# A change to a kernel

A Trainium2 kernel in raw Bass. Each change is traced through the code before it is run; then its result is given, and at the end why.

## The inputs

From the reference program:

~~~python
kernel_name = 'mk_decoder_preln_d2_seqx_r8_749c0c'
~~~

The reference program's inputs, by name, type and shape:

~~~text
x: float32 [4, 256, 256]
ctx_2048: float32 [4, 256, 256]
mask_BxS2_ik0: int32 [4, 256]
L0_attn_Wq: float32 [256, 32, 64]
L0_attn_bq: float32 [32, 64]
L0_attn_Wk: float32 [256, 8, 64]
L0_attn_bk: float32 [8, 64]
L0_attn_Wv: float32 [256, 8, 64]
L0_attn_bv: float32 [8, 64]
L0_attn_Wo: float32 [32, 64, 256]
L0_attn_bo: float32 [256]
L0_attn_sinks: float32 [32]
L0_xattn_Wq: float32 [256, 256]
L0_xattn_bq: float32 [256]
L0_xattn_Wk: float32 [256, 256]
L0_xattn_bk: float32 [256]
L0_xattn_Wv: float32 [256, 256]
L0_xattn_bv: float32 [256]
L0_xattn_Wo: float32 [256, 256]
L0_xattn_bo: float32 [256]
L0_xattn_ln_gamma: float32 [256]
L0_xattn_ln_beta: float32 [256]
L0_xattn_residual_scale: float32 []
L0_ffn_router_weight: float32 [8, 256]
L0_ffn_gate_up_proj: float32 [8, 352, 256]
L0_ffn_down_proj: float32 [8, 256, 176]
L0_ffn_sh_gate_w: float32 [704, 256]
L0_ffn_sh_up_w: float32 [704, 256]
L0_ffn_sh_down_w: float32 [256, 704]
L0_ffn_shared_gate_w: float32 [1, 256]
L1_attn_wq: float32 [2048, 256]
L1_attn_bq: float32 [2048]
L1_attn_wk: float32 [2048, 256]
L1_attn_bk: float32 [2048]
L1_attn_wv: float32 [2048, 256]
L1_attn_bv: float32 [2048]
L1_attn_wo: float32 [256, 2048]
L1_attn_bo: float32 [256]
L1_attn_ln_g: float32 [256]
L1_attn_ln_b: float32 [256]
L1_xattn_Wh: float32 [2, 128, 128]
L1_xattn_wg_w: float32 [256, 256]
L1_xattn_wo_w: float32 [256, 256]
L1_xattn_gn_gamma: float32 [256]
L1_xattn_gn_beta: float32 [256]
L1_ffn_W_q: float32 [256, 128]
L1_ffn_keys: float32 [2, 64, 64]
L1_ffn_down_embed: float32 [512, 256]
L1_ffn_up_embed: float32 [512, 256]
L1_ffn_gate_w: float32 [256, 1024]
L1_ffn_up_w: float32 [256, 1024]
L1_ffn_down_w: float32 [1024, 256]
~~~

## The kernel

This version passes the check below. Parts that the changes do not touch are left out, as marked.

~~~python
from contextlib import ExitStack
import numpy as np
import concourse.bass as bass
import concourse.mybir as mybir
from concourse.alu_op_type import AluOpType as ALU
F32 = mybir.dt.float32
F32R = mybir.dt.float32r
BF16 = mybir.dt.bfloat16
U32 = mybir.dt.uint32
ACT = mybir.ActivationFunctionType
AX = mybir.AxisListType
P = 128
B, S, D = 4, 256, 256
T = B * S
NT = T // P
KD = D // P
NC = 512
NH2 = T // NC
# ... lines 19 to 47 left out
class Kernel:
# ... lines 49 to 51 left out
        self.xn = self.sb(ctx, "xn", [P, NT, D])
# ... lines 53 to 66 left out
    def fetch(self, eng, src, *groups):
        for group in groups:
            for name, shape, _ in AHEAD[group]:
                tile = self.tile[name]
                where = src[name] if name in src else src[name[:-1]][int(name[-1])]
                eng.dma_start(tile[tuple([slice(None)] * len(shape))], where).then_inc(self.arrived[group], 16)
    def wait(self, eng, group):
        eng.wait_ge(self.arrived[group], 16 * len(AHEAD[group]))
    def sb(self, ctx, name, shape, dt=F32):
        return ctx.enter_context(self.nc.sbuf_tensor("sb_" + name, shape, dt))
    def ps(self, ctx, name, n=NC):
        return ctx.enter_context(self.nc.psum_tensor(name, [P, n], F32))
    def sem(self, name):
        s = self.nc.alloc_semaphore(name=name)
        self.sems.append(s)
        return s
# ... lines 83 to 95 left out
def split_product(nc, out, a, b, start, stop, **kw):
    for i, (p, q) in enumerate(((1, 0), (0, 1), (0, 0))):
        ins = nc.tensor.matmul(out, a[p], b[q], start=start and i == 0, stop=stop and i == 2, **kw)
    return ins
HALF = NT // 2
def row_stats(nc, dve, k, src, done, turn, half):
    tiles = range(half * HALF, (half + 1) * HALF)
    for t in tiles:
        nc.vector.bn_stats(k.stats[:, t, :], src[:, t, :]).then_inc(done, 1)
    dve.wait_ge(done, (turn * 2 + half) * 2 * HALF + HALF)
    for t in tiles:
        nc.vector.bn_aggr(k.mv[:, t, :], k.stats[:, t, :]).then_inc(done, 1)
def root_ready(turn, half):
    return 1 + 2 * (turn * 2 + half + 1)
def row_scale(nc, dve, k, src, dst, rstd_ready, turn, half, out_sem):
    dve.wait_ge(rstd_ready, root_ready(turn, half))
    for t in range(half * HALF, (half + 1) * HALF):
        nc.vector.tensor_scalar(dst[:, t, :], src[:, t, :], k.mv[:, t, 0:1], k.rstd[:, t:t + 1],
                                ALU.subtract, ALU.mult).then_inc(out_sem, 1)
def row_scale_by(nc, dve, k, src, by, plus, mid, dst, done, rstd_ready, turn, half, mid_sem, count, out_sem):
    tiles = range(half * HALF, (half + 1) * HALF)
    dve.wait_ge(done, (turn * 2 + half + 1) * 2 * HALF)
    for t in tiles:
        nc.vector.scalar_tensor_tensor(out=mid[:, t, :], in0=src[:, t, :], scalar=k.mv[:, t, 0:1], in1=by(t),
                                       op0=ALU.subtract, op1=ALU.mult).then_inc(mid_sem, 1)
    dve.wait_ge(rstd_ready, root_ready(turn, half))
    for n, t in enumerate(tiles):
        dve.wait_ge(mid_sem, count + n + 1)
        nc.vector.scalar_tensor_tensor(out=dst[:, t, :], in0=mid[:, t, :], scalar=k.rstd[:, t:t + 1], in1=plus(t),
                                       op0=ALU.mult, op1=ALU.add).then_inc(out_sem, 1)
def norm_rows(nc, dve, k, src, dst, done, rstd_ready, turn, out_sem):
    for half in range(2):
        row_stats(nc, dve, k, src, done, turn, half)
    for half in range(2):
# ... lines 130 to 132 left out
def inverse_root(nc, pool, k, done, rstd_ready, turn, eps=LN_EPS, halves=range(2)):
    for half in halves:
        cols = slice(half * HALF, (half + 1) * HALF)
        pool.wait_ge(done, (turn * 2 + half + 1) * 2 * HALF)
        nc.gpsimd.tensor_scalar(k.ve[:, cols], k.mv[:, cols, 1], eps, None, ALU.add).then_inc(rstd_ready, 1)
        pool.wait_ge(rstd_ready, root_ready(turn, half) - 1)
        nc.gpsimd.tensor_tensor(k.rstd[:, cols], k.ve[:, cols], k.minus_half[:, cols], ALU.pow).then_inc(rstd_ready, 1)
# ... lines 140 to 148 left out
def attention_0(nc, k, src):
    with ExitStack() as ctx:
        sb = lambda name, shape, dt=F32: k.sb(ctx, "a0_" + name, shape, dt)
# ... lines 152 to 154 left out
        parts = lambda name, shape: [sb(f"{name}_{part}", shape, F32R) for part in ("high", "low")]
# ... lines 156 to 160 left out
        qT = [[sb(f"qT{i}{j}", [P, T]) for j in range(A0_PAIRS)] for i in range(2)]
# ... lines 162 to 176 left out
        pp = k.ps(ctx, "a0_pp")
        pS = [k.ps(ctx, f"a0_pS{i}") for i in range(2)]
# ... lines 179 to 184 left out
        sem = lambda name: k.sem("a0_" + name)
# ... lines 186 to 189 left out
        scored, maxed, probs, turnedP, PT_ready = (sem("scored"), sem("maxed"), sem("probs"),
# ... lines 191 to 236 left out
        def _(pool):
# ... lines 238 to 240 left out
            def project(G, par, c):
                pool.wait_ge(roped, G * 6 + c + 1)
                if c < 4:
                    half = c % 2
                    nc.gpsimd.tensor_tensor(qT[par][c // 2][:, half * NC:(half + 1) * NC],
                                            t1[c % 2][:, :, :].rearrange("p b s -> p (b s)"),
                                            t2[c % 2][:, :, :].rearrange("p b s -> p (b s)"),
                                            ALU.add).then_inc(chunk, 1)
                else:
                    half = c - 4
                    pool.wait_ge(chunk, G * NCH + c)
                    nc.gpsimd.tensor_tensor(kr[:, :, :], t1[c % 2][:, :, :], t2[c % 2][:, :, :],
                                            ALU.add).then_inc(kr_done, 1)
# ... lines 254 to 259 left out
            def low(counter, n, whole, part, done):
                pool.wait_ge(counter, n)
                nc.gpsimd.tensor_tensor(part[1][:, :], whole, part[0][:, :], ALU.subtract).then_inc(done, 1)
# ... lines 263 to 278 left out
        def _(act):
# ... lines 280 to 292 left out
            for j in (0, 2, 1, 3):
                act.wait_ge(turned, (j % NH2) + 1)
                high_of(nc, part_of(k.xs[0], j), turn_banks[j][:, :]).then_inc(x_high, 1)
            def exps(G, par, u):
                U = G * A0_U + u
# ... lines 298 to 300 left out
                for h in range(2):
                    out = nc.scalar.activation(Pm[u % 4][:, h, :], nS[u % 2][:, h, :], ACT.Exp,
                                               bias=nm[(u // 2) % 4][:, 2 * (u % 2) + h:2 * (u % 2) + h + 1],
                                               scale=-1.0)
                out.then_inc(probs, 1)
            def evac_PT(G, u):
                U = G * A0_U + u
# ... lines 308 to 335 left out
        def _(dve):
# ... lines 337 to 345 left out
            for t in range(NT):
                nc.vector.tensor_tensor(k.x[:, t, :], k.x[:, t, :], bo[:, :], ALU.add).then_inc(bo_in, 1)
            dve.wait_ge(bo_in, NT)
            def rope(G, par, c):
                n = c % 2
                bias = w[par][:, A0_W - A0_NB + c // 2:A0_W - A0_NB + c // 2 + 1]
# ... lines 352 to 362 left out
                nc.vector.scalar_tensor_tensor(out=t2[n][hi, :, :], in0=a[lo], scalar=bias[lo],
                                               in1=cs(sinq, lo), op0=ALU.add, op1=ALU.mult).then_inc(roped, 1)
            def values(t):
                dve.wait_ge(valued, t + 1)
                nc.vector.tensor_tensor(v[:, :, t, 0:A0_D], v_banks[t % 4][:, :].rearrange("p (g n) -> p g n", g=A0_G),
                                        bv[:, :].rearrange("p (g n) -> p g n", g=A0_G), ALU.add).then_inc(v_ready, 1)
            def sinks(G, par):
# ... lines 370 to 372 left out
                nc.vector.tensor_scalar(nsink[par][:, :], w[par][:, sink:sink + A0_R], -1.0, None,
                                        ALU.mult).then_inc(ns_ready, 1)
            def maxima(G, par, u):
                U, j = G * A0_U + u, u // 2
                k.wait(dve, "a0")
                dve.wait_ge(scored, U + 1)
# ... lines 379 to 395 left out
            def outputs(G, j):
# ... lines 397 to 399 left out
                nc.vector.tensor_tensor(den[:, 0, :], o[:, :, A0_D], es[j % 4][:, :], ALU.add).then_inc(den_ready, 1)
# ... lines 401 to 405 left out
                nc.vector.tensor_tensor(O[j % 2][:, :, :], o[:, :, 0:A0_D],
                                        den[:, 1, :].rearrange("p (h o) -> p h o", o=1).to_broadcast([P, A0_R, A0_D]),
                                        ALU.mult).then_inc(O_ready, 1)
            def add_y(G, j):
# ... lines 410 to 412 left out
                nc.vector.tensor_tensor(k.x[:, j, :], pY[:, 0:D], k.x[:, j, :], ALU.add).then_inc(added, 1)
# ... lines 414 to 447 left out
        def _(pe):
            k.wait(pe, "ident")
            turn_rows(nc, pe, k, turn_banks, xn_ready, 0, turned)
            def chunk_of(G, par, c):
# ... lines 452 to 457 left out
                for d in range(KD):
                    off = (d * A0_PAIRS * P + col) if c < 4 else (A0_NQ + d * P)
                    out = split_product(nc, pp[:, :], [g[:, off:off + P] for g in ws[par]],
                                        [x[:, d, half * NC:(half + 1) * NC] for x in k.xs],
                                        start=(d == 0), stop=(d == KD - 1))
                out.then_inc(proj, 1)
            def values_of(t):
                if t >= 4:
                    pe.wait_ge(v_ready, t - 3)
                for d in range(KD):
                    out = split_product(nc, v_banks[t % 4][:, :], [x[:, d, t * P:(t + 1) * P] for x in k.xs],
                                        [g[:, d * NC:(d + 1) * NC] for g in wvs],
                                        start=(d == 0), stop=(d == KD - 1))
                out.then_inc(valued, 1)
            def scores(G, par, u):
                U, b, qt, pair = G * A0_U + u, u // 4, (u // 2) % 2, u % 2
# ... lines 474 to 477 left out
                c = b * S + qt * P
                nc.tensor.matmul(pS[u % 2][:, :], qT[par][pair][:, c:c + P],
                                 kz[par][:, b, :, :].rearrange("p h s -> p (h s)"),
                                 start=True, stop=True).then_inc(scored, 1)
            def values_at(G, t):
                return v[:, G, t, :] if isinstance(G, int) else v[:, bass.ds(G, 1), t, :].rearrange("p g n -> p (g n)")
            def turn_P(G, u):
                U = G * A0_U + u
# ... lines 486 to 513 left out
            def project_out(G, par, j):
# ... lines 515 to 519 left out
                for c in range(2):
                    out = split_product(nc, pY[:, 0:D], [g[:, c * P:(c + 1) * P] for g in OT[j % 2]],
# ... lines 522 to 554 left out
def norm_and_turn(nc, k, ctx, tag, banks, eps=LN_EPS, split=False, whole=True):
    sem = lambda name: k.sem(f"{tag}_{name}")
    ln, rstd_ready, xn_ready, turned, xT_ready = (sem("ln"), sem("rstd_ready"), sem("xn_ready"),
                                                  sem("turned"), sem("xT_ready"))
    def on_vector(dve):
        norm_rows(nc, dve, k, k.x, k.xn, ln, rstd_ready, 0, xn_ready)
# ... lines 561 to 568 left out
    def part(tile, j):
        return tile[:, j // NH2, (j % NH2) * NC:(j % NH2 + 1) * NC]
    BY_HALF = (0, 2, 1, 3)
    def on_scalar(act):
        for j in BY_HALF:
            act.wait_ge(turned, (j % NH2) + 1)
            if whole:
                nc.scalar.copy(part(k.xT, j), banks[j][:, :]).then_inc(xT_ready, 1)
            if split:
                high_of(nc, part(k.xs[0], j), banks[j][:, :]).then_inc(high_ready, 1)
    def lows_on_vector(dve):
        for i, j in enumerate(BY_HALF):
            dve.wait_ge(high_ready, i + 1)
            low_of(nc, part(k.xs[1], j), part(k.xT, j) if whole else banks[j][:, :], part(k.xs[0], j))\
                .then_inc(low_ready, 1)
    if split:
        return on_vector, on_gpsimd, on_tensor, on_scalar, lows_on_vector, low_ready
    return on_vector, on_gpsimd, on_tensor, on_scalar, (ln, rstd_ready, xn_ready, xT_ready)
X0_H, X0_D = 16, 16
X0_HM = P // X0_D
X0_U = 2 * X0_H // 2
X0_CLIP = 50.0
def cross_attention_0(nc, k, src):
    with ExitStack() as ctx:
        sb = lambda name, shape, dt=F32: k.sb(ctx, "x0_" + name, shape, dt)
        w = k.tile["x0_w"]
        cT = k.tile["ctxT"]
        cols = k.tile["x0_cols"]
        rows = k.tile["x0_rows"]
# ... lines 598 to 613 stand in the diff
        pOT = k.ps(ctx, "x0_pOT")
        pY = [k.ps(ctx, f"x0_pY{i}") for i in range(2)]
        sem = lambda name: k.sem("x0_" + name)
        on_vector, on_gpsimd, on_tensor, on_scalar, (ln, rstd_ready, xn_ready, xT_ready) = \
# ... lines 618 to 623 stand in the diff
        rec_ready, O_ready, turnedO, OT_ready = sem("rec_ready"), sem("O_ready"), sem("turnedO"), sem("OT_ready")
        projected, shaped, scaled, dn, summed = (sem("projected"), sem("shaped"), sem("scaled"), sem("dn"),
                                                 sem("summed"))
        block = ctx.enter_context(nc.Block())
# ... lines 628 to 648 stand in the diff
            k.wait(act, "x0")
# ... lines 650 to 665 stand in the diff
                if U < B * X0_U:
                    kt = u % 2
                    act.wait_ge(clip_done, U + 1)
                    if U == 0:
                        act.wait_ge(consts, 3)
                    if U >= 6:
                        act.wait_ge(weighed, (U - 6) // 2 + 1)
                    nc.scalar.activation(PT[U % 6][:, :, :], clipped[U % 2][:, :, :], ACT.Exp,
                                         scale=keep[:, 2 * b + kt:2 * b + kt + 1],
                                         bias=drop[:, 2 * b + kt:2 * b + kt + 1]).then_inc(probs, 1)
                    if u == 4 and b + 1 < B:
                        queries_out(b + 1)
                for qt in range(2):
                    r = U - X0_U - 8 - qt
                    if r >= 0 and r % X0_U == 0:
                        j = 2 * (r // X0_U) + qt
                        act.wait_ge(turnedO, j + 1)
                        nc.scalar.copy(OT[qt][:, :, :].rearrange("p c q -> p (c q)"), pOT[:, 0:2 * P])\
                            .then_inc(OT_ready, 1)
        @block.vector
# ... lines 686 to 691 stand in the diff
            nc.vector.tensor_scalar(drop[:, :], keep[:, :], 1.0, X0_CLIP, ALU.subtract, ALU.mult).then_inc(consts, 1)
            dve.wait_ge(xn_ready, NT)
            for t in range(NT):
                nc.vector.tensor_tensor(k.x[:, t, :], k.x[:, t, :], rows[:, 3, :], ALU.add).then_inc(shaped, 1)
            def normalise(b, qt):
                j = 2 * b + qt
                dve.wait_ge(weighed, X0_H // 2 * (b + 1))
                o = pO[qt][:, 0:X0_H * (X0_D + 1)].rearrange("p (h n) -> p h n", h=X0_H)
                nc.vector.reciprocal(rec[:, qt, :], o[:, :, X0_D]).then_inc(rec_ready, 1)
                dve.wait_ge(rec_ready, j + 1)
                if b >= 1:
                    dve.wait_ge(turnedO, j - 1)
                nc.vector.tensor_tensor(O[qt][:, :, :], o[:, :, 0:X0_D],
                                        rec[:, qt, :].rearrange("p (h o) -> p h o", o=1).to_broadcast([P, X0_H, X0_D]),
                                        ALU.mult).then_inc(O_ready, 1)
            def scale_delta(b, qt):
                j = 2 * b + qt
                dve.wait_ge(projected, j + 1)
                nc.vector.tensor_tensor(delta[:, j, :], pY[qt][:, 0:D], rows[:, 1, :],
                                        ALU.add).then_inc(scaled, 1)
                dve.wait_ge(scaled, 2 * j + 1)
                nc.vector.tensor_scalar(delta[:, j, :], delta[:, j, :], rs[:, 0:1], None, ALU.mult)\
                    .then_inc(scaled, 1)
            def add_normed(half):
                dve.wait_ge(scaled, (half + 1) * NT)
                row_stats(nc, dve, k, delta, ln, 1, half)
                if half == 0:
                    dve.wait_ge(shaped, NT)
# ... lines 720 to 733 stand in the diff
                        dve.wait_ge(probs, U - 1)
                    nc.vector.tensor_scalar(clipped[U % 2][:, :, :].rearrange("p h s -> p (h s)"), pS[U % 2][:, :],
                                            X0_CLIP, -X0_CLIP, ALU.min, ALU.max).then_inc(clip_done, 1)
                for qt in range(2):
                    r = U - X0_U - 3
                    if r >= 0 and r % X0_U == 0:
                        normalise(r // X0_U, qt)
# ... lines 741 to 748 stand in the diff
            k.wait(pe, "x0")
            k.wait(pe, "ctx")
            for m in range(KD):
                for half in range(NH2):
                    for d in range(KD):
                        out = nc.tensor.matmul(front[2 * m + half][:, :], w[:, 1, d, m * P:(m + 1) * P],
                                               cT[:, d, half * NC:(half + 1) * NC], start=(d == 0), stop=(d == KD - 1))
                    out.then_inc(keyed, 1)
            for t in range(NT):
                for d in range(KD):
                    out = nc.tensor.matmul(back[t // 2][:, (t % 2) * D:(t % 2 + 1) * D], cT[:, d, t * P:(t + 1) * P],
                                           w[:, 2, d, :], start=(d == 0), stop=(d == KD - 1))
                if t % 2 == 1:
                    out.then_inc(valued, 1)
            pe.wait_ge(k_out, 4)
            on_tensor(pe)
            def project_queries(b):
# ... lines 766 to 772 stand in the diff
                                               k.xT[:, d, b * S:(b + 1) * S], start=(d == 0), stop=(d == KD - 1))
                out.then_inc(proj, 1)
# ... lines 775 to 787 stand in the diff
                if n == 0:
                    pe.wait_ge(v_out, NT)
                    pe.wait_ge(ones_set, 1)
                if pair == 0:
                    if b >= 1:
                        pe.wait_ge(O_ready, 2 * b)
                for h in range(2):
                    c0 = (2 * pair + h) * (X0_D + 1)
                    for qt in range(2):
                        for kt in range(2):
                            out = nc.tensor.matmul(pO[qt][:, c0:c0 + X0_D + 1],
                                                   PT[(2 * n + kt) % 6][:, h, qt * P:(qt + 1) * P],
                                                   v[:, 2 * b + kt, 2 * pair + h, :], start=(kt == 0), stop=(kt == 1))
                out.then_inc(weighed, 1)
            def turn_O(b, qt):
                j = 2 * b + qt
                pe.wait_ge(O_ready, j + 1)
                if j >= 1:
                    pe.wait_ge(OT_ready, j)
                for c in range(KD):
                    out = nc.tensor.transpose(pOT[:, c * P:(c + 1) * P],
                                              O[qt][:, c * X0_HM:(c + 1) * X0_HM, :].rearrange("p h n -> p (h n)"),
                                              k.tile["ident"][:, :])
                out.then_inc(turnedO, 1)
            def project_out(b, qt):
                j = 2 * b + qt
                pe.wait_ge(OT_ready, j + 1)
                if b >= 1:
                    pe.wait_ge(scaled, 2 * (j - 2) + 1)
                for c in range(KD):
                    out = nc.tensor.matmul(pY[qt][:, 0:D], OT[qt][:, c, :], w[:, 3, c, :],
# ... lines 819 to 821 left out
            for U in range(B * X0_U + 12):
                b, u = U // X0_U, U % X0_U
                if U < B * X0_U:
                    scores(U)
                    if u == 4 and b + 1 < B:
                        project_queries(b + 1)
                if U % 2 == 0 and 0 <= (U - 4) // 2 < B * X0_H // 2 and U >= 4:
                    weigh((U - 4) // 2)
                for qt in range(2):
                    r = U - X0_U - 8 - qt
                    if r >= 0 and r % X0_U == 0:
                        turn_O(r // X0_U, qt)
                    r = U - X0_U - 9 - qt
                    if r >= 0 and r % X0_U == 0:
                        project_out(r // X0_U, qt)
# ... lines 837 to 843 left out
def experts_0(nc, k, src):
    with ExitStack() as ctx:
        sb = lambda name, shape, dt=F32: k.sb(ctx, "m0_" + name, shape, dt)
# ... lines 847 to 856 left out
        combT = sb("combT", [M0_COLS, T])
        zeros = sb("zeros", [P, NC], BF16)
        gu = [k.tile[f"m0_gu{i}"] for i in range(2)]
        dn = [k.tile[f"m0_dn{i}"] for i in range(2)]
        cw = [sb(f"cw{i}", [P, T]) for i in range(2)]
        parts = lambda name, shape: [sb(f"{name}_{part}", shape, F32R) for part in ("high", "low")]
        gus = [parts(f"gu{i}", [P, 2 * D]) for i in range(2)]
        dns = [parts(f"dn{i}", [P, D]) for i in range(2)]
        sg = [sb(f"sg{i}", [P, NC]) for i in range(2)]
        hu = [sb(f"hu{h}", [P, NC]) for h in range(2)]
        hT = [sb(f"hT{h}", [P, NC]) for h in range(2)]
        hs = [parts(f"h{i}", [P, T]) for i in range(2)]
# ... lines 869 to 871 left out
        table = nc.dram_tensor("m0_table", (M0_COLS, M0_PER, T), F32, kind="Internal").ap()
        sem = lambda name: k.sem("m0_" + name)
# ... lines 874 to 889 left out
        def tiles(eng, step):
            step(0, 0)
            step(1, 1)
            with eng.Fori(0, PAIRS) as i:
# ... lines 894 to 901 left out
        def _(sp):
            sp.wait_ge(combT_ready, 2)
            spread_rows = combT[:, :].rearrange("e (o t) -> e o t", o=1).to_broadcast([M0_COLS, M0_PER, T])
# ... lines 905 to 918 left out
            def per_granule(rows, n):
                g = rows[bass.ds(n * (P // M0_GRAN), P // M0_GRAN)]
                return g.rearrange("(g o) t -> g o t", o=1).to_broadcast([P // M0_GRAN, M0_GRAN, T])
# ... lines 922 to 932 left out
        def _(act):
# ... lines 934 to 951 left out
            for h in range(2):
                act.wait_ge(turnedC, 1)
                nc.scalar.copy(combT[:, h * NC:(h + 1) * NC], acc[1 + h][0:M0_COLS, :]).then_inc(combT_ready, 1)
            def step(n, par):
# ... lines 956 to 963 left out
                for h in range(2):
                    act.wait_ge(h_ready, 2 * n + h + 1)
                    high_of(nc, hs[par][0][:, h * NC:(h + 1) * NC], hT[h][:, :]).then_inc(h_high, 1)
            tiles(act, step)
        @block.vector
        def _(dve):
# ... lines 970 to 995 left out
            nc.vector.tensor_scalar(gap[:, :, 1:2], lg[:, :, M0_E:M0_E + 1], -1.0, None, ALU.mult).then_inc(gates, 1)
# ... lines 997 to 1003 left out
            nc.vector.tensor_scalar(eg[:, :, :], eg[:, :, :], 1.0, None, ALU.add).then_inc(comb_ready, 1)
# ... lines 1005 to 1007 left out
            nc.vector.tensor_scalar(eg[:, :, 0:1], eg[:, :, 0:1], 1.0, None, ALU.subtract).then_inc(comb_ready, 1)
            dve.wait_ge(comb_ready, 6)
            nc.vector.tensor_tensor(share[:, :, 2:3], eg[:, :, 0:1], share[:, :, 0:1], ALU.mult).then_inc(comb_ready, 1)
# ... lines 1011 to 1018 left out
            nc.vector.tensor_tensor(comb[:, :, 0:M0_E], hot[:, :, 0, :], hot[:, :, 1, :], ALU.add).then_inc(comb_ready, 1)
            def times_up(n, par):
                for h in range(2):
# ... lines 1022 to 1024 left out
                    nc.vector.tensor_tensor(hu[h][:, :], sg[h][:, :], pu[h][:, :], ALU.mult).then_inc(up_done, 1)
            def times_combine(n, par):
                dve.wait_ge(cw_in[par], arrivals(n, par, 0))
                for h in range(2):
# ... lines 1029 to 1031 left out
                    nc.vector.tensor_tensor(hT[h][:, :], hu[h][:, :], cw[par][:, h * NC:(h + 1) * NC],
                                            ALU.mult).then_inc(h_ready, 1)
# ... lines 1034 to 1042 left out
            for a in range(4):
                nc.vector.tensor_tensor(k.x[:, 2 * a:2 * a + 2, :], acc[a][:, :].rearrange("p (t n) -> p t n", t=2),
                                        k.x[:, 2 * a:2 * a + 2, :], ALU.add).then_inc(added, 1)
# ... lines 1046 to 1105 left out
def attention_1(nc, k, src):
    with ExitStack() as ctx:
        sb = lambda name, shape, dt=F32: k.sb(ctx, "a1_" + name, shape, dt)
# ... lines 1109 to 1111 left out
        parts = lambda name, shape: [sb(f"{name}_{part}", shape, F32R) for part in ("high", "low")]
# ... lines 1113 to 1118 left out
        qT = [sb(f"qT{i}", [P, T]) for i in range(2)]
        kT = [sb(f"kT{i}", [P, T]) for i in range(2)]
# ... lines 1121 to 1131 left out
        pp = [k.ps(ctx, f"a1_pp{i}") for i in range(2)]
        pS = [k.ps(ctx, f"a1_pS{i}") for i in range(2)]
# ... lines 1134 to 1138 left out
        sem = lambda name: k.sem("a1_" + name)
# ... lines 1140 to 1148 left out
        scored, maxed, probs, turnedP, PT_ready = (sem("scored"), sem("maxed"), sem("probs"),
# ... lines 1150 to 1169 left out
        def arrived(eng, H, par, sems):
            if not isinstance(H, int):
                eng.wait_ge(sems[par], (H + (2 - par)) * 8 - 16)
            elif H >= 2:
                eng.wait_ge(sems[par], 16 * (H // 2))
# ... lines 1175 to 1195 left out
        def _(pool):
# ... lines 1197 to 1200 left out
            def low(counter, n, whole, part, done, by=1):
                pool.wait_ge(counter, n)
                nc.gpsimd.tensor_tensor(part[1][:, :], whole, part[0][:, :], ALU.subtract).then_inc(done, by)
            def w_low(X, par):
                low(w_high, X + 1, w[par][:, 0:2 * KD * P], ws[par], w_split)
            def project(X, par):
                for c in range(4):
                    pool.wait_ge(roped, X * 4 + (c + 1))
                    dst, half = (qT, kT)[c // 2][par], c % 2
                    nc.gpsimd.tensor_tensor(dst[:, half * NC:(half + 1) * NC],
                                            t1[c % 2][:, :, :].rearrange("p b s -> p (b s)"),
                                            t2[c % 2][:, :, :].rearrange("p b s -> p (b s)"),
                                            ALU.add).then_inc(chunk, 1)
# ... lines 1214 to 1228 left out
        def _(act):
# ... lines 1230 to 1243 left out
            for j in (0, 2, 1, 3):
                act.wait_ge(turned, (j % NH2) + 1)
                high_of(nc, part_of(k.xs[0], j), turn_banks[j][:, :]).then_inc(x_high, 1)
            def values(X, c):
# ... lines 1248 to 1251 left out
                nc.scalar.copy(v[:, :, 2 * n:2 * n + 2, 0:P],
                               pp[c % 2][:, :].rearrange("p (t h n) -> p h t n", t=2, h=2)).then_inc(v_ready, 1)
            def swap(X, par, c):
# ... lines 1255 to 1258 left out
                bias = w[par][:, A1_W - 2 + kind:A1_W - 1 + kind]
                lo, hi = slice(0, 64), slice(64, 128)
                for a, b in ((lo, hi), (hi, lo)):
                    out = nc.scalar.activation(t2[n][a, :, :].rearrange("p b s -> p (b s)"), pp[n][b, :], ACT.Identity,
                                               bias=bias[b])
                out.then_inc(swapped, 1)
            def step(H, par, first=False, last=False, drain=False):
# ... lines 1266 to 1273 left out
                for b in range(A1_U if not drain else 2):
# ... lines 1275 to 1280 left out
                    if not drain:
                        act.wait_ge(maxed, H * A1_U + (b + 1))
                        nc.scalar.activation(Pm[b % 2][:, 0:P], nS[b % 2][:, 0:P], ACT.Exp,
                                             bias=nm[b % 2][:, 0:1], scale=-1.0)
                        nc.scalar.activation(Pm[b % 2][:, P:3 * P], nS[b % 2][:, P:3 * P], ACT.Exp,
                                             bias=nm[b % 2][:, 1:2], scale=-1.0).then_inc(probs, 1)
# ... lines 1287 to 1301 left out
        def _(dve):
# ... lines 1303 to 1315 left out
            def base_tile(t):
                nc.vector.tensor_tensor(k.x[:, t, :], k.x[:, t, :], rows[:, 2, :], ALU.add).then_inc(based, 1)
                dve.wait_ge(based, NT + 2 * t + 1)
                nc.vector.tensor_tensor(k.x[:, t, :], k.x[:, t, :], hn[:, t, :], ALU.add).then_inc(based, 1)
            def rope(X, par, c):
                n, kind = c % 2, c // 2
                bias = w[par][:, A1_W - 2 + kind:A1_W - 1 + kind]
# ... lines 1323 to 1326 left out
                nc.vector.tensor_tensor(t2[n][:, :, :], t2[n][:, :, :], table(1), ALU.mult).then_inc(roped, 1)
            def maxima(H, b):
                dve.wait_ge(scored, H * A1_U + (b + 1))
# ... lines 1330 to 1334 left out
                nc.vector.tensor_tensor_reduce(nS[b % 2][:, P:3 * P], pS[b % 2][:, P:3 * P], cmask[:, P:3 * P], -1.0,
                                               3.0e38, ALU.add, ALU.min, nm[b % 2][:, 1:2]).then_inc(maxed, 1)
# ... lines 1337 to 1350 left out
            def add_y(H, u):
# ... lines 1352 to 1354 left out
                nc.vector.tensor_tensor(k.x[:, 2 * u:2 * u + 2, :], pY[:, :].rearrange("p (c n) -> p c n", c=2),
                                        k.x[:, 2 * u:2 * u + 2, :], ALU.add).then_inc(added, 1)
# ... lines 1357 to 1387 left out
        def _(pe):
# ... lines 1389 to 1415 left out
            def scores(H, par, b):
# ... lines 1417 to 1422 left out
                nc.tensor.matmul(pS[b % 2][:, P:3 * P], qT[par][:, c + P:c + S], kT[par][:, c:c + S],
                                 start=True, stop=True).then_inc(scored, 1)
# ... lines 1425 to 1488 left out
def retention_1(nc, k, src):
    with ExitStack() as ctx:
        sb = lambda name, shape, dt=F32: k.sb(ctx, "x1_" + name, shape, dt)
# ... lines 1492 to 1504 left out
        sem = lambda name: k.sem("x1_" + name)
# ... lines 1506 to 1508 left out
        scored, raw_ready, A_ready, weighed, O_ready = (sem("scored"), sem("raw_ready"), sem("A_ready"),
# ... lines 1510 to 1520 left out
        def _(act):
# ... lines 1522 to 1539 left out
            for h in range(X1_H):
                for st in range(2):
                    act.wait_ge(weighed, 2 * h + st + 1)
                    nc.scalar.copy(O[:, st:NT:2, h * P:(h + 1) * P],
                                   ba[2 * h + st][:, :].rearrange("p (b n) -> p b n", b=B)).then_inc(O_ready, 1)
            for j in (0, 2, 1, 3):
                act.wait_ge(turned, (j % NH2) + 1)
                nc.scalar.copy(k.xT[:, j // NH2, (j % NH2) * NC:(j % NH2 + 1) * NC], bb[j][:, :]).then_inc(mT_ready, 1)
        @block.vector
        def _(dve):
            on_vector(dve)
            k.wait(dve, "x1")
            for h in range(X1_H):
                dve.wait_ge(scored, h + 1)
                nc.vector.tensor_tensor(raw[:, h, :], bb[h][:, 0:3 * P], decay[:, h, :], ALU.mult).then_inc(raw_ready, 1)
                dve.wait_ge(raw_ready, 2 * h + 1)
                nc.vector.scalar_tensor_tensor(out=A[:, h, 0:3 * P], in0=raw[:, h, :], scalar=-1.0, in1=raw[:, h, :],
                                               op0=ALU.mult, op1=ALU.max).then_inc(raw_ready, 1)
# ... lines 1558 to 1560 left out
            for t in range(NT):
                nc.vector.tensor_tensor(Wg[:, t, :], W[:, t, :], rows[:, 0, :], ALU.mult).then_inc(shaped, 1)
                nc.vector.tensor_tensor(Wb[:, t, :], W[:, t, :], rows[:, 1, :], ALU.mult).then_inc(shaped, 1)
# ... lines 1564 to 1570 left out
            for g in range(4):
                dve.wait_ge(projected, g + 1)
                nc.vector.tensor_tensor(k.x[:, 2 * g:2 * g + 2, :], ba[g][:, :].rearrange("p (t n) -> p t n", t=2),
                                        k.x[:, 2 * g:2 * g + 2, :], ALU.add).then_inc(added, 1)
            dve.wait_ge(added, 4)
        @block.tensor
        def _(pe):
# ... lines 1578 to 1612 left out
            for h in range(X1_H):
# ... lines 1614 to 1619 left out
                out.then_inc(scored, 1)
# ... lines 1621 to 1644 left out
def memory_1(nc, k, src):
    with ExitStack() as ctx:
        sb = lambda name, shape, dt=F32: k.sb(ctx, "f1_" + name, shape, dt)
# ... lines 1648 to 1673 left out
        parts = lambda name, shape: [sb(f"{name}_{part}", shape, F32R) for part in ("high", "low")]
# ... lines 1675 to 1681 left out
        sem = lambda name: k.sem("f1_" + name)
# ... lines 1683 to 1709 left out
        def _(pool):
# ... lines 1711 to 1714 left out
            def sum_of_scalars(i):
# ... lines 1716 to 1719 left out
                else:
                    pool.wait_ge(hot_used, i)
                    nc.gpsimd.tensor_tensor(PW[:, j, :], PW[:, j, :], hota[i % 3][:, :], ALU.add).then_inc(hot_used, 1)
            n = 0
            of_scalar = 0
            for j in POOL_TILES:
                for c in range(F1_TOP):
                    out = PW[:, j, :] if c == 0 else hotp[c % 2][:, :]
                    nc.gpsimd.tensor_scalar(out, iota[:, :], expert[:, j, c:c + 1], ex[:, j, c:c + 1],
                                            ALU.is_equal, ALU.mult).then_inc(pool_step, 1)
# ... lines 1730 to 1741 left out
        def _(act):
# ... lines 1743 to 1767 left out
            for s in range(2):
                for half in range(NH2):
                    act.wait_ge(queried, 2 * s + half + 1)
                    nc.scalar.copy(QI[:, half * NC:(half + 1) * NC, s], acc[2 * s + half][0:F1_R, :]).then_inc(QI_ready, 1)
            spread = 0
            for n in range(TILES):
# ... lines 1774 to 1785 left out
                for h in range(2):
                    act.wait_ge(h_ready, 2 * n + h + 1)
                    high_of(nc, hs[n % 2][0][:, h * NC:(h + 1) * NC], hT[h][:, :]).then_inc(h_high, 1)
# ... lines 1789 to 1796 left out
        def _(dve):
            on_vector(dve)
            k.wait(dve, "f1")
            done = [0]
            def link(ins, wait=True):
                done[0] += 1
                ins.then_inc(step_done, 1)
                if wait:
                    dve.wait_ge(step_done, done[0])
# ... lines 1806 to 1809 left out
            def tile_of(n, between=lambda part: None):
# ... lines 1811 to 1813 left out
                for h in range(2):
# ... lines 1815 to 1818 left out
                    nc.vector.tensor_tensor(hT[h][:, :], sg[h][:, :], pu[h][:, :], ALU.mult).then_inc(h_ready, 1)
# ... lines 1820 to 1837 left out
            def best_sums():
                dve.wait_ge(step_done, done[0])
# ... lines 1840 to 1845 left out
                nc.vector.tensor_tensor(ex[:, :, :], best[:, :, :], best[:, :, 0:1].to_broadcast([P, NT, F1_TOP]),
                                        ALU.subtract).then_inc(best_ready, 1)
# ... lines 1848 to 1868 left out
            def mix():
# ... lines 1870 to 1874 left out
                nc.vector.tensor_scalar(nex[:, :, :], ex[:, :, :], -1.0, None, ALU.mult).then_inc(mix_ready, 1)
                dve.wait_ge(mix_ready, 1)
            summed = [0, 0]
            def spread_weight(i):
# ... lines 1879 to 1881 left out
                link(nc.vector.tensor_scalar(hotv[i % 3][:, :], iota[:, :], expert[:, j, c:c + 1], ex[:, j, c:c + 1],
                                             ALU.is_equal, ALU.mult), wait=False)
            def add_weight(i, after):
# ... lines 1885 to 1891 left out
                if c == F1_TOP - 1:
                    dve.wait_ge(step_done, done[0])
                    dve.sem_inc(built, 1)
            def spread_weights(first, last):
                dve.wait_ge(step_done, done[0])
# ... lines 1897 to 1928 left out
            for a in range(4):
                nc.vector.tensor_tensor(k.x[:, 2 * a:2 * a + 2, :], acc[a][:, :].rearrange("p (t n) -> p t n", t=2),
                                        k.x[:, 2 * a:2 * a + 2, :], ALU.add).then_inc(added, 1)
# ... lines 1932 to 2028 left out
    half = A0_D // 2
# ... lines 2030 to 2074 left out
    half = P // 2
# ... lines 2076 to 2123 left out
~~~

## The check

Each version is built for the chip and then run in the instruction-level simulator with its race detector on. The run must end, and the outputs must be finite and agree with the reference within bounds. A version can fail by a data race, a semaphore race, a deadlock, NaN or inf, wrong values, a read of memory that it has not written, or a refusal by the build. The simulator fills memory that was never written with NaN and refuses most reads of bytes that still belong to an earlier tile.

## Change 1, to the kernel above

~~~diff
--- before.py
+++ after.py
@@ -598,16 +598,17 @@
         hmask, rs, mask = k.tile["x0_hmask"], k.tile["x0_rs"], k.tile["x0_mask"]
         keep = sb("keep", [P, NT])
         drop = sb("drop", [P, NT])
-        qT = sb("qT", [P, KD, S])
-        qz = [sb(f"qz{i}", [P, X0_H, S]) for i in range(2)]
-        kT = sb("kT", [P, KD, T])
+        parts = lambda name, shape: [sb(f"{name}_{part}", shape, F32R) for part in ("high", "low")]
+        qT = [parts(f"qT{i}", [P, KD, S]) for i in range(2)]
+        qz = [parts(f"qz{m}", [P, X0_HM, S]) for m in range(KD)]
+        kT = parts("kT", [P, KD, T])
         v = sb("v", [P, NT, X0_H, X0_D + 1])
         clipped = [sb(f"clipped{i}", [P, 2, S]) for i in range(2)]
         PT = [sb(f"PT{i}", [P, 2, S]) for i in range(6)]
         rec = sb("rec", [P, 2, X0_H])
         O = [sb(f"O{i}", [P, X0_H, X0_D]) for i in range(2)]
         OT = [sb(f"OT{i}", [P, KD, P]) for i in range(2)]
-        delta = sb("delta", [P, NT, D])
+        delta = k.xn
         pp = k.ps(ctx, "x0_pp")
         pS = [k.ps(ctx, f"x0_pS{i}") for i in range(2)]
         pO = [k.ps(ctx, f"x0_pO{i}") for i in range(2)]
@@ -618,6 +619,7 @@
             norm_and_turn(nc, k, ctx, "x0", [pS[0], pS[1], pO[0], pO[1]])
         front, back = [pS[0], pS[1], pO[0], pO[1]], [pp, pOT, pY[0], pY[1]]
         ones_set = sem("ones_set")
+        k_high, q_high = sem("k_high"), sem("q_high")
         consts, keyed, k_out, valued, v_out = sem("consts"), sem("keyed"), sem("k_out"), sem("valued"), sem("v_out")
         proj, q_out, qz_ready = sem("proj"), sem("q_out"), sem("qz_ready")
         scored, clip_done, probs, weighed = sem("scored"), sem("clip_done"), sem("probs"), sem("weighed")
@@ -628,21 +630,25 @@
         @block.sync
         def _(sp):
             k.fetch(sp, src, "a1", "x1", "f1")
+        def spread_heads(eng, b, m):
+            for part in range(2):
+                eng.tensor_tensor(qz[m][part][:, :, :],
+                                  qT[b % 2][part][:, m:m + 1, :].to_broadcast([P, X0_HM, S]),
+                                  hmask[:, :].rearrange("p (h o) -> p h o", o=1).to_broadcast([P, X0_HM, S]),
+                                  ALU.mult).then_inc(qz_ready, 1)
         @block.gpsimd
         def _(pool):
             nc.gpsimd.memset(v[:, :, :, X0_D:X0_D + 1], 1.0).then_inc(ones_set, 1)
             on_gpsimd(pool)
             k.wait(pool, "x0")
             for b in range(B):
-                pool.wait_ge(q_out, 2 * b + 2)
-                if b >= 2:
-                    pool.wait_ge(scored, X0_U * (b - 1))
                 for m in range(KD):
-                    nc.gpsimd.tensor_tensor(
-                        qz[b % 2][:, m * X0_HM:(m + 1) * X0_HM, :],
-                        qT[:, m:m + 1, :].to_broadcast([P, X0_HM, S]),
-                        hmask[:, :].rearrange("p (h o) -> p h o", o=1).to_broadcast([P, X0_HM, S]),
-                        ALU.mult).then_inc(qz_ready, 1)
+                    if (b, m) != (0, 0):
+                        if m == 0 or b == 0:
+                            pool.wait_ge(q_out, b + 1)
+                        if b >= 1:
+                            pool.wait_ge(scored, X0_U * (b - 1) + X0_U // 2 * (m + 1))
+                        spread_heads(nc.gpsimd, b, m)
             inverse_root(nc, pool, k, ln, rstd_ready, 1)
         @block.scalar
         def _(act):
@@ -650,16 +656,16 @@
             for m in range(KD):
                 for half in range(NH2):
                     act.wait_ge(keyed, 2 * m + half + 1)
-                    nc.scalar.activation(kT[:, m, half * NC:(half + 1) * NC], front[2 * m + half][:, :], ACT.Identity,
-                                         bias=cols[:, 2 + m:3 + m]).then_inc(k_out, 1)
+                    nc.scalar.activation(kT[0][:, m, half * NC:(half + 1) * NC], front[2 * m + half][:, :], ACT.Identity,
+                                         bias=cols[:, 2 + m:3 + m]).then_inc(k_high, 1)
             on_scalar(act)
             def queries_out(b):
                 act.wait_ge(proj, b + 1)
-                if b >= 1:
-                    act.wait_ge(qz_ready, 2 * b)
+                if b >= 2:
+                    act.wait_ge(qz_ready, 4 * (b - 1))
                 for m in range(KD):
-                    nc.scalar.activation(qT[:, m, :], pp[:, m * S:(m + 1) * S], ACT.Identity,
-                                         bias=cols[:, m:m + 1]).then_inc(q_out, 1)
+                    nc.scalar.activation(qT[b % 2][0][:, m, :], pp[:, m * S:(m + 1) * S], ACT.Identity,
+                                         bias=cols[:, m:m + 1]).then_inc(q_high, 1)
             queries_out(0)
             for U in range(B * X0_U + 10):
                 b, u = U // X0_U, U % X0_U
@@ -686,6 +692,13 @@
         def _(dve):
             on_vector(dve)
             k.wait(dve, "x0")
+            for m in range(KD):
+                for half in range(NH2):
+                    dve.wait_ge(k_high, 2 * m + half + 1)
+                    cols_ = slice(half * NC, (half + 1) * NC)
+                    nc.vector.scalar_tensor_tensor(out=kT[1][:, m, cols_], in0=front[2 * m + half][:, :],
+                                                   scalar=cols[:, 2 + m:3 + m], in1=kT[0][:, m, cols_],
+                                                   op0=ALU.add, op1=ALU.subtract).then_inc(k_out, 1)
             nc.vector.tensor_scalar(rs[:, :], rs[:, :], 0.0, 0.3, ALU.max, ALU.min).then_inc(consts, 1)
             nc.vector.tensor_scalar(keep[:, :], mask[:, :], 0.5, None, ALU.is_gt).then_inc(consts, 1)
             dve.wait_ge(consts, 2)
@@ -720,14 +733,28 @@
                 row_scale_by(nc, dve, k, delta, lambda t: rows[:, 2, :], lambda t: k.x[:, t, :], delta, k.x,
                              ln, rstd_ready, 1, half, summed, half * HALF, dn)
                 dve.wait_ge(dn, (half + 1) * HALF)
+            def queries_low(b):
+                dve.wait_ge(q_high, 2 * b + 2)
+                for m in range(KD):
+                    out = nc.vector.scalar_tensor_tensor(out=qT[b % 2][1][:, m, :], in0=pp[:, m * S:(m + 1) * S],
+                                                         scalar=cols[:, m:m + 1], in1=qT[b % 2][0][:, m, :],
+                                                         op0=ALU.add, op1=ALU.subtract)
+                out.then_inc(q_out, 1)
             bv = rows[:, 0, :].rearrange("p (h n) -> p h n", h=X0_H)
             for t in range(NT):
                 dve.wait_ge(valued, t // 2 + 1)
                 nc.vector.tensor_tensor(v[:, t, :, 0:X0_D],
                                         back[t // 2][:, (t % 2) * D:(t % 2 + 1) * D].rearrange("p (h n) -> p h n", h=X0_H),
                                         bv, ALU.add).then_inc(v_out, 1)
+            queries_low(0)
+            dve.wait_ge(q_out, 1)
+            spread_heads(nc.vector, 0, 0)
             for U in range(B * X0_U + 12):
                 b, u = U // X0_U, U % X0_U
+                if u == 6 and b + 1 < B:
+                    queries_low(b + 1)
+                if U == (B - 1) * X0_U + 4:
+                    add_normed(0)
                 if U < B * X0_U:
                     dve.wait_ge(scored, U + 1)
                     if U >= 2:
@@ -741,8 +768,6 @@
                     r = U - X0_U - 10 - qt
                     if r >= 0 and r % X0_U == 0:
                         scale_delta(r // X0_U, qt)
-                        if r // X0_U == 1 and qt == 1:
-                            add_normed(0)
             add_normed(1)
         @block.tensor
         def _(pe):
@@ -766,7 +791,7 @@
                 if b == 0:
                     pe.wait_ge(v_out, 2)
                 else:
-                    pe.wait_ge(q_out, 2 * b)
+                    pe.wait_ge(q_out, b)
                 for m in range(KD):
                     for d in range(KD):
                         out = nc.tensor.matmul(pp[:, m * S:(m + 1) * S], w[:, 0, d, m * P:(m + 1) * P],
@@ -775,13 +800,14 @@
             def scores(U):
                 b, u = U // X0_U, U % X0_U
                 h, kt = 2 * (u // 2), u % 2
-                if u == 0:
-                    pe.wait_ge(qz_ready, 2 * b + 2)
+                if u % (X0_U // 2) == 0:
+                    pe.wait_ge(qz_ready, 4 * b + 2 * (u // (X0_U // 2)) + 2)
                 if U >= 2:
                     pe.wait_ge(clip_done, U - 1)
-                nc.tensor.matmul(pS[U % 2][:, :], kT[:, h // X0_HM, b * S + kt * P:b * S + (kt + 1) * P],
-                                 qz[b % 2][:, h:h + 2, :].rearrange("p h s -> p (h s)"),
-                                 start=True, stop=True).then_inc(scored, 1)
+                m = h // X0_HM
+                split_product(nc, pS[U % 2][:, :], [g[:, m, b * S + kt * P:b * S + (kt + 1) * P] for g in kT],
+                              [g[:, h % X0_HM:h % X0_HM + 2, :].rearrange("p h s -> p (h s)") for g in qz[m]],
+                              start=True, stop=True).then_inc(scored, 1)
             def weigh(n):
                 b, pair = n // (X0_H // 2), n % (X0_H // 2)
                 pe.wait_ge(probs, 2 * n + 2)
~~~

### Trace

1. The hunks, in order.
 - a: `qT`, `qz` and `kT` become high/low F32R pairs. `qz[m]` is now indexed by m, and `delta` becomes `k.xn`.
 - b: new semaphores `k_high` and `q_high`.
 - c: `spread_heads` adds 2 to `qz_ready` per call. Pool skips (0, 0) and takes new waits.
 - d: ScalarE writes the high parts. `queries_out` waits `qz_ready` >= 4(b-1) from b = 2.
 - e: VectorE writes the low part of `kT` and increments `k_out`.
 - f: VectorE gains `queries_low`, and `spread_heads(nc.vector, 0, 0)` before the U loop.
 - g: `add_normed(0)` moves to U = 52.
 - h: `project_queries` waits `q_out` >= b. `scores` waits `qz_ready` at u = 0 and 8 and uses `split_product`.

2. Space per partition. `qT` goes from 2 to 8 KiB. `qz` was 2 x 16 and is now 4 x 8 KiB, so it stays level. `kT` goes from 8 to 16 KiB, and `delta` frees 8 KiB. The growth is 6 KiB. The total cannot be formed, because the other allocations are left out.

3. Are the new operands legal? `low_of` and `low` in other blocks already write F32R parts from VectorE and GpSimd. `queries_low` reads one tensor from PSUM (`pp`) and two operands from SBUF, so the Trainium skill's PSUM page, which limits a VectorE instruction to one PSUM tensor input, is kept. GpSimd's `spread_heads` touches only SBUF. The score output is 2 x 256 = 512 fp32, one bank, and `start` is set on the first of the three products only. Nothing is refused here.

4. `kT` parts. ScalarE evacuates bank 2m+half and raises `k_high`, and VectorE waits `2 * m + half + 1` before it reads the same bank and `kT[0]`. By then ScalarE has moved to another bank. PE waits `k_out` >= 4 before `on_tensor(pe)` reuses these banks. VectorE reaches this code after `on_vector(dve)`, whose `rstd` comes from `on_gpsimd`, and neither needs `k_out`. No cycle is visible, and the banks are ordered.

5. `qT` parts and `pp`. For b = 0, `queries_out(0)` raises `q_high` to 2, `queries_low(0)` waits 2, and `q_out` becomes 1 after its second operation. `project_queries(1)` waits `q_out` >= 1, so both readers of `pp` are finished. For b = 2, ScalarE overwrites `qT[0]` only after `qz_ready` >= 4, which is every spread of b = 0. For b = 3 it waits 8, which is every spread of b = 1. VectorE's low write follows through `q_high`. These reuses close.

6. `qz` reuse. Pool at (1, 0) waits `q_out` >= 2 and `scored` >= 0 + 8 = 8, the last reader of `qz[0]` for b = 0. At (1, 1) it waits `scored` >= 16. At (3, 1) it waits 32 + 16 = 48. All readers of the old contents have then finished, since `split_product` returns its last matmul and matmuls complete in order.

7. Could moving `add_normed(0)` deadlock? `scale_delta` runs for b = 0 at U = 26 and 27, and for b = 1 at U = 42 and 43, so `scaled` reaches 8 before U = 52. `row_scale_by` waits `rstd_ready` >= 7, which pool raises after (3, 1). That needs `scored` 48 and `q_out` 4, and `queries_low(3)` ran at U = 38. PE reaches 48 with `clip_done` below 48, already given. No cycle. The statistics wait in `row_stats` is (2 + 0) * 8 + 4 = 20, and the first turn left 16, so it matches.

8. `delta` as `k.xn`. The first write to it is in `scale_delta`, after `projected`. PE's projections follow `on_tensor(pe)` on the same in-order engine, so the transposes of `xn` are complete. This alias is ordered.

9. Who raises `qz_ready` first? Pool, for b = 0: the test `(b, m) != (0, 0)` skips m = 0. For m = 1 it runs `pool.wait_ge(q_out, 1)` and then `spread_heads(nc.gpsimd, 0, 1)`, two increments for `qz[1][0]` and `qz[1][1]`. VectorE runs `dve.wait_ge(q_out, 1)` and then `spread_heads(nc.vector, 0, 0)`, two increments for `qz[0][0]` and `qz[0][1]`. Both start from the same event, and neither waits for the other.

10. What does PE require? `scores(0)`: u = 0, wait `4 * 0 + 2 * 0 + 2` = 2, and then it reads `qz[0][0]` and `qz[0][1]`. Which increments make 2? They can be both of VectorE's, both of pool's, or one of each. Only the first case covers what is read. Does an earlier wait on PE cover VectorE's spread? `project_queries(0)` waits `v_out` >= 2, which precedes the spread in VectorE's program, and nothing printed before `scores(0)` can see the spread's end. The suspicion holds.

11. Times make the mix likely. Each spread covers 2048 elements per partition. The Trainium skill's GPSIMD page gives an fp32 `tensor_tensor` add of 2048 as about 2293 ns on VectorE and 4497 ns on GpSimd. If this multiply is alike, VectorE's first ends near 2.3 us, pool's first near 4.5 us and VectorE's second near 4.6 us. Even in the other order, the wait is still one that different increments can meet.

12. Later waits on the semaphore. At U = 8 the value needed is 4. Pool's next increment needs `q_out` >= 2, which VectorE issues at its U = 6 after its own spread, and `scored` >= 8, which PE issues before that wait. All four increments of b = 0 are then required. At U = 16 the value 6 comes from pool alone. Only the first wait is ambiguous.

13. Weighing. The reuse of `qz`, `qT`, `pp` and `xn` is ordered, and no cycle is visible. The fault is two unordered producers on `qz_ready` against a wait for 2 out of 4, present on every schedule. The unordered read of `qz[0][1]` is its consequence and would count as a data race. The semaphore itself is the root and should be named first.

Verdict before the run: it fails with a semaphore race (chance of passing: 5 in 100).

### Result

The version failed with a semaphore race.

~~~text
SemaphoreRace: PE (I-4922) waits for semaphore $167 x0_qz_ready >= 2, which can be met by DVE (I-4540) (incremented it to 1), DVE (I-4541) (incremented it to 2) and also by Pool (I-4201) (incremented it to 3), Pool (I-4202) (incremented it to 4): on hardware the wait may pass after either.
~~~

## Trying a fix

Step 10 found it: PE (I-4922) waits `x0_qz_ready` >= 2, meant for DVE's I-4540 and I-4541, while Pool's I-4201 and I-4202 are unordered against them. Making Pool wait for DVE's two before its first spread keeps every count.

~~~diff
--- before.py
+++ after.py
@@ -645,4 +645,6 @@
                 for m in range(KD):
                     if (b, m) != (0, 0):
+                        if b == 0:
+                            pool.wait_ge(qz_ready, 2)
                         if m == 0 or b == 0:
                             pool.wait_ge(q_out, b + 1)
~~~

Pool's increments to 3 and 4 now follow DVE's 1 and 2, so the wait for 2 can only mean `qz[0]`. DVE's spread needs nothing that Pool does after the new wait, and PE asks for 4 only at U = 8, so no cycle appears. Totals and space stay as they were. The remaining risk is a later fault, in left-out lines or values, that the first one hid. Chance of passing: 88 in 100.

The patched version passed the check.

The run confirms the forecast: the race is gone, nothing it hid showed, and the left-out lines held in the check (not run on a chip). The patch cures the fault but adds more order than the data need. Pool's (0, 1) spread writes only `qz[1]`, which VectorE's spread of `qz[0]` does not touch, so neither needs to follow the other. A semaphore of VectorE's own would avoid that order, with the later thresholds recounted.

## Why change 1 failed

Where every increment adds 1 and no earlier wait covers the counted ones, as here, a wait for a count is sound only if each increment it does not count is ordered after the wait, or after the increments it does count; that rule is settled from the checking tools' source. Before the change, Pool alone raised `qz_ready`, two per b in program order, so `2 * b + 2` had one meaning.

A chip would be exposed to harm. The Trainium skill's architecture page says that engines run in parallel and synchronize only through semaphores. PE could then multiply by bytes of `qz[0]` not yet written (not run).

The trace in hindsight. Step 10 decided it: 2 out of 4 increments, with no printed wait on PE covering VectorE's spread. Step 12 holds too, and the patched version leaves its later thresholds as they were.

Step 11 rests on a guess, `If this multiply is alike`. Its estimate of Pool's first increment just before VectorE's second did not show in the simulated run, where DVE made 1 and 2 and Pool 3 and 4. It also times the two engines' spreads as if they ran side by side. Each VectorE instruction of the spread has two SBUF inputs, so it contends with a Pool instruction that reads SBUF, and the one that starts second waits for the shared ports. The order on a chip was not run.

Step 13 names only `qz[0][1]` as read unordered; with both increments from Pool, as step 10 allows, `qz[0][0]` is exposed as well.

Step 2 left its total open, and steps 4, 7 and 8 lean partly on left-out lines. The patched version keeps those allocations and that order, and it passed, which settles them for the check.

To carry over. When part of a job moves to a second engine but keeps incrementing the same semaphore, check for each wait whether the other engine's increments alone, or a mix, can reach the threshold before the needed write is done. Recount every other wait on that semaphore too.
